# A change to a kernel

A Trainium2 kernel in raw Bass. Each change is traced through the code before it is run; then its result is given, and at the end why.

## The inputs

From the reference program:

~~~python
kernel_name = 'mk_flamingo_gated_d1_seqx_r4_ca9f71'
~~~

The reference program's inputs, by name, type and shape:

~~~text
x: float32 [4, 512, 256]
ctx_512: float32 [4, 1601, 128]
g_xattn: float32 [1]
g_ffn: float32 [1]
L0_xattn_Wk: float32 [256, 256]
L0_xattn_bk: float32 [256]
L0_xattn_Wq: float32 [256, 256]
L0_xattn_bq: float32 [256]
L0_xattn_Wv: float32 [256, 256]
L0_xattn_bv: float32 [256]
L0_xattn_Wck: float32 [128, 256]
L0_xattn_bck: float32 [256]
L0_xattn_Wcq: float32 [256, 256]
L0_xattn_bcq: float32 [256]
L0_xattn_Wcv: float32 [128, 256]
L0_xattn_bcv: float32 [256]
L0_xattn_Wp: float32 [256, 256]
L0_xattn_bp: float32 [256]
L0_ffn_sg: float32 [704, 256]
L0_ffn_su: float32 [704, 256]
L0_ffn_sd: float32 [256, 704]
L0_ffn_rg: float32 [7, 704, 256]
L0_ffn_ru: float32 [7, 704, 256]
L0_ffn_rd: float32 [7, 256, 704]
L0_ffn_wr: float32 [7, 256]
L0_ffn_rb: float32 [7]
~~~

## The kernel

This version passes the check below. Parts that the changes do not touch are left out, as marked.

~~~python
from contextlib import ExitStack
import numpy as np
import concourse.bass as bass
from concourse import mybir
F32 = mybir.dt.float32
BF16 = mybir.dt.bfloat16
U32 = mybir.dt.uint32
ACT = mybir.ActivationFunctionType
ALU = mybir.AluOpType
AX_X = mybir.AxisListType.X
P = 128
B, T, C = 4, 512, 256
# ... lines 13 to 22 left out
NE, I = 7, 704
# ... lines 24 to 47 left out
MAX_PIECES = (CROSS_PIECES[0:1] + [("tail",), ("left", 1)] + CROSS_PIECES[1:4] + [("diag",)] + CROSS_PIECES[4:11]
              + [("left", 3)] + CROSS_PIECES[11:])
NMAX = len(MAX_PIECES)
NDVE = NMAX - 1
# ... lines 52 to 54 left out
GROUPS = [[(X, 0, 0), (X, 1, 512)], [(X, 2, 0), (Y, 0, 512)], [(X, 3, 0), (X, 4, 512)], [(X, 5, 0), (Y, 1, 512)],
          [(X, 6, 0), (X, 7, 512)], [(X, 8, 0), (X, 12, 512)], [(X, 9, 0), (X, 10, 512)],
          [(X, 11, 0), (Y, 2, 512), (Y, 3, 768)]]
BUFFER = [0, 1, 2, 3, 4, 5, 2, 3]
BUF_AT = [2048, 3072, 0, 1024, 4096, 5120]
BUF_END = 6144
NG = len(GROUPS)
PHASES = [[(X, 0), (X, 1), (X, 2), (Y, 0)], [(X, 3), (X, 4), (X, 5), (Y, 1)],
          [(X, 6), (X, 7), (X, 8), (X, 12)], [(X, 9), (X, 10), (X, 11), (Y, 2), (Y, 3)]]
NPH = len(PHASES)
EXPS_BY = [2, 4, 6, NG]
MASKS_BY = [1, 2, 2, TT]
MASKED = [(0, 1), (1, 3), (2, 7), (3, 7)]
WHERE = {(c, kt): BUF_AT[BUFFER[g]] + c0 for g, grp in enumerate(GROUPS) for c, kt, c0 in grp}
NR = 4
VR = 2
NQ = 5
CROSS, SELF, REST_SUMS = (0, 1, 2), 3, 4
CPAD = CT * P
KSIZE, QSIZE = (T + CPAD) // 2, T
BACK = 2
DONE = NMAX - BACK
MAXED = NMAX + DONE
NREDUCED = NU * NDVE - (MAXED - 2)
LN_SUMS_AT, LN_STD_AT, LN_ROWS_AT = [15, 20, 20, 20], [10, 15, 15, 15], [8, 11, 11, 11]
def numbered(order):
    out, maxes, scores = [], 0, 0
    for word in order.split():
        if word == "max":
            out.append(("max", maxes))
            maxes += 1
        elif word == "score":
            out += [("score", scores, i) for i in range(len(GROUPS[scores]))]
            scores += 1
        elif word.startswith("values"):
            out.append(("values", int(word[-1])))
        else:
            out.append((word,))
    assert maxes == NMAX and scores == NG
    return out
PE_ORDER = numbered("max score max score max values3 "
                    "max score max score rows max max max values0 "
                    "max max score max score max max values1 "
                    "spare max score max score max rest values2")
FIRST_SCORES = [item for item in PE_ORDER if item[0] == "score" and item[1] < 2]
FIRST_ORDER = FIRST_SCORES + [item for item in PE_ORDER if item not in FIRST_SCORES]
ENTRIES = [item for item in PE_ORDER if item[0] in ("max", "spare", "rest")]
RING = 3
assert len(ENTRIES) % RING == 0
XN_BANK = [0, 1, 4, 5, 6, 7, 4, 5]
GH = P // D
NGRP = NU // GH
BEGUN = GH - 2
TURNS = NGRP - 1
DENS_IN, RECIP_IN, SUMS_IN, OUT_IN, RECIP_AT = 3, 4, 6, 7, 6
assert GH % NR == 0 and BEGUN >= 2
def group_of(u):
    done = u - BEGUN
    return divmod(done, GH) if 0 <= done < GH * TURNS else (None, None)
def run_steps(step):
    for u in range(NU):
# ... lines 116 to 121 stand in the diff
def width(cross, kt):
    return T if cross else T - kt * P
def program(nc, a):
    ctx = ExitStack()
    with ctx:
        def sb(name, shape, dt=F32):
            return ctx.enter_context(nc.sbuf_tensor(name, shape, dt))
        def sem(name):
            return ctx.enter_context(nc.semaphore(name))
        q_parts = nc.dram_tensor("q_parts", (NU, D, 3, 2 * T), BF16, kind="Internal").ap()
        k_parts = nc.dram_tensor("k_parts", (NU, D, 3, T + TC), BF16, kind="Internal").ap()
        o_parts = nc.dram_tensor("o_parts", (NU, NQ * VW, T), F32, kind="Internal").ap()
        recip_rows = nc.dram_tensor("recip_rows", (NGRP, 2, GH, T), F32, kind="Internal").ap()
        xn_rows = nc.dram_tensor("xn_rows", (NTOK, C), F32, kind="Internal").ap()
        ps = ctx.enter_context(nc.psum_tensor("ps", [P, 7, 512], F32))
        ps7 = ctx.enter_context(nc.psum_tensor("ps7", [P, 512], F32))
        x = sb("x", [P, NT, C])
        xnT = sb("xnT", [P, B, 2, T])
        yT = xnT[:, :, :, :].rearrange("p b k t -> p (b k) t")
        shared = sb("shared", [P, NT * C])
        xn = shared[:, :].rearrange("p (t c) -> p t c", t=NT)
        parts = [("values", NU * VT * D), ("big", B * TC), ("kst", (NR - 1) * KSIZE), ("qst", (NR - 1) * QSIZE),
                 ("vst", VR * VT * VW), ("wq", 6 * C), ("wck", C), ("wv", 2 * C), ("wcv", C), ("res", NB * 512)]
        place, end = {}, 0
        for part, n in parts:
            place[part] = (end, end + n)
            end += n
        arena = sb("arena", [P, max(end, (NE + 1) * WE)])
        def region(part):
            return arena[:, place[part][0]:place[part][1]]
        v_all = region("values").rearrange("p (u t d) -> p u t d", u=NU, t=VT)
        big = region("big")
        ctxT = big
        identb = sb("identb", [P, P], BF16)
        ident = sb("ident", [P, P])
        masks = region("qst")[:, 0:2 * P]
        wq = region("wq").rearrange("p (w k c) -> p w k c", w=3, k=2)
        wck = region("wck")
        wv = region("wv").rearrange("p (k c) -> p k c", k=2)
        wcv = region("wcv")
        wp = sb("wp", [P, 2, C])
        bqk = sb("bqk", [P, 4, 2])
        bv = sb("bv", [P, 3, C])
        gates = sb("gates", [P, 2])
        tg = sb("tg", [P, 2])
        warm = sb("warm", [P, 1])
        wr = sb("wr", [P, 2, NE])
        rb = sb("rb", [P, E8])
        desc = sb("desc", [P, E8])
        st = sb("st", [P, NT, 6])
        mv = sb("mv", [P, NT, 2])
        sd = sb("sd", [P, NT])
        rs = sb("rs", [P, NT])
        work = sb("work", [P, 3 * 1024])
        cut = work[:, :].bitcast(BF16).rearrange("p (b i t) -> p b i t", b=NB, i=3)
        res = region("res").rearrange("p (b t) -> p b t", b=NB)
        assert KSIZE + QSIZE <= 6 * T
        kst = [region("kst")[:, r * KSIZE:(r + 1) * KSIZE] for r in range(NR - 1)]
        qst = [region("qst")[:, r * QSIZE:(r + 1) * QSIZE] for r in range(NR - 1)]
        kst.append(shared[:, 0:KSIZE])
# ... lines 182 to 210 left out
        e2 = sb("e2", [P, NT])
        rd = sb("rd", [P, NT])
        weight = sb("weight", [P, TOP, NT])
        tile_expert = sb("tile_expert", [P, NSLOT], U32)
        result_row = sb("result_row", [P, NSLOT], U32)
        slot_weight = router[:, 0:NSLOT]
        rt_end = [(NE - 1) * WE]
        def rt(*shape):
            n = int(np.prod(shape))
            o = rt_end[0]
            rt_end[0] += n
            assert rt_end[0] <= NE * WE
            v = arena[:, o:o + n]
            if len(shape) == 2:
                v = v.rearrange("p (a b) -> p a b", a=shape[0])
            if len(shape) == 3:
                v = v.rearrange("p (a b c) -> p a b c", a=shape[0], b=shape[1])
            return v
        rconst = rt(ROUTE_COLS)
        before, ones, slot_of, bounds, below, tile_no, tile_begin, token_no, spare_row = [
            rconst[:, c0:c1] for c0, c1 in ROUTE_AT]
        counts = rt(NT, E8)
        ntiles = rt(E8)
        earlier = rt(E8, E8)
        start = rt(E8)
        expert_no = rt(NSLOT)
        at = rt(NT, E8)
        taken = rt(NT, E8)
        slot = rt(TOP, NT)
        slot_tile = rt(TOP, NT)
        lane = rt(TOP, NT)
        from_tile = rt(NT, NSLOT + 1)
        PARTS = 5
        row_in = rt(NT * PARTS * NSLOT // 2).bitcast(BF16).rearrange("p (t w i) -> p t w i", t=NT, w=PARTS)
        weight_part = router[:, P // 2:P // 2 + 3 * TOP * NT // 2].bitcast(BF16).rearrange("p (w k t) -> p w k t", w=3, k=TOP)
        weight_left = router[:, 0:TOP * NT].rearrange("p (k t) -> p k t", k=TOP)
        lanes = rt(2 * 4 * P)
        in_lane = lanes[:, 0:4 * P].bitcast(BF16).rearrange("p (a b c) -> p a b c", a=2, b=4)
        one_slot = lanes[:, 4 * P:4 * P + NT * NSLOT // 2].bitcast(BF16).rearrange("p (t i) -> p t i", t=NT)
        passed = lanes[:, 0:E8 * NT].rearrange("p (e t) -> p e t", e=E8)
        reached = lanes[:, E8 * NT:E8 * NT + NSLOT * (NE - 1)].rearrange("p (i e) -> p i e", i=NSLOT)
        LEAD = NT // 2
        running = lanes[:, 4 * P:4 * P + 2 * (LEAD + NT) * E8].rearrange("p (b t e) -> p b t e", b=2, t=LEAD + NT)
        table_read = lanes[:, 7 * P - 64:7 * P - 64 + PARTS * NSLOT].rearrange("p (w i) -> p w i", w=PARTS)
        table, empty, result_at = [lanes[:, 4 * P + i * NSLOT:4 * P + (i + 1) * NSLOT] for i in range(3)]
        weights = arena[:, 0:(NE + 1) * WE].rearrange("p (e w) -> p e w", e=NE + 1)
        wgus = weights[:, SHARED, 0:4 * I].rearrange("p (k i) -> p k i", k=2)
        wds = weights[:, SHARED, 4 * I:WE].rearrange("p (i c) -> p i c", i=IT)
        LENT = 3
        hT = [h.rearrange("p (i t) -> p i t", i=IT) for h in (
            arena[:, LENT * WE:LENT * WE + IT * T], shared[:, 0:IT * T], work[:, :], shared[:, 0:IT * T])]
        HT_TILES = IT * T // C
        xg = wp
        yt = bv
        QUARTER, PIECE = P // 4, C // 4
        back = bv[:, 2, 0:NSLOT]
        row_at = bv[:, 2, NSLOT:2 * NSLOT].bitcast(U32)
        xgT = work[:, 0:4 * P].rearrange("p (b k t) -> p b k t", b=2, k=2)
        hidT = work[:, 4 * P:4 * P + 2 * WHOLE * P].rearrange("p (b i t) -> p b i t", b=2, i=WHOLE)
        hid_rest = work[:, WHOLE * T:WHOLE * T + 2 * P].rearrange("p (b t) -> p b t", b=2)
        gu_of = weights[:, :, 0:4 * I].rearrange("p e (j k i) -> p e j k i", j=2, k=2)
# ... lines 272 to 278 stand in the diff
                 "first_rows rows_out took_ready counts_mm counts_out lane_ready table_mm table_out "
                 "shared_load routed_load route_load up_mm silu_done h_done rest_zeros down_mm acc_done gathered0 gathered1 xT_ready "
                 "copied up2_mm silu2_done h2_done down2_mm y_ready scattered based routed rows_ready2").split()
        S = {n: sem(n) for n in names}
        scr = [S[f"scr{i}"] for i in range(NS)]
        stack = [S[f"stack{i}"] for i in range(NR)]
        sequence = [S["x_first"], S["seq1"], S["seq2"], S["seq3"]]
        gathered = [S["gathered0"], S["gathered1"]]
        o_written = [S["o_even"], S["o_odd"]]
        rest_written = [S["rest_even"], S["rest_odd"]]
        block = ctx.enter_context(nc.Block())
        def bank_of(*item):
            return (ps[:, 4, :], ps[:, 5, :], ps7[:, :])[ENTRIES.index(item) % RING]
        rows_bank = ps[:, 6, 0:P]
        NPROJ = 6
        def proj_bank(t):
            if t >= 2 * NPROJ:
                return (ps[:, 4, 0:C], ps[:, 5, 0:C], ps[:, 6, 0:C], ps7[:, 0:C])[t % TT]
            return (ps[:, 4, 0:C], ps[:, 5, 0:C], ps7[:, 0:C], ps[:, 2, 0:C], ps[:, 3, 0:C], ps[:, 6, 0:C])[t % NPROJ]
        def xn_bank(n):
            return ps7[:, :] if XN_BANK[n] == 7 else ps[:, XN_BANK[n], :]
        def down_bank(tb, t):
            bank = (ps[:, 6, :], ps7)[t // 2] if tb == B - 1 else ps[:, 4 + t // 2, :]
            return bank[:, (t % 2) * C:(t % 2 + 1) * C]
        def up_bank(b, j):
            return ps[:, (0, 1, 2)[j] if b == 0 else (3, 5, 6)[j], :]
        def result_bank(b):
            return ps[:, 4, 0:C] if b == 0 else ps7[:, 0:C]
        def sequences(b0, b1):
            return (x[:, b0 * TT:b1 * TT, :], a["x"][b0 * T:b1 * T].rearrange("(t p) c -> p t c", p=P))
        first_cols = PREP_CHUNKS[0][1]
        first_loads = [
            (ctxT[:, 0:first_cols], a["ctxT"][:, 0:first_cols]), (wcv, a["Wcv"]), (wck, a["Wck"]),
        ]
        bias_loads = [(bqk[:, :, :], a["bqk"]), (bv[:, 1, :], a["bvp"][:, 1, :])]
        early_loads = [(ctxT[:, first_cols:TC], a["ctxT"][:, first_cols:TC])]
        weight_loads = [
            (ident[:, :], a["ident"]),
            (wq[:, 0], a["Wq"].rearrange("(k p) c -> p k c", p=P)),
            (wq[:, 1], a["Wcq"].rearrange("(k p) c -> p k c", p=P)),
            (wq[:, 2], a["Wk"].rearrange("(k p) c -> p k c", p=P)),
            (wv, a["Wv"].rearrange("(k p) c -> p k c", p=P)),
            (bv[:, 0, :], a["bvp"][:, 0, :]), (bv[:, 2, :], a["bvp"][:, 2, :]),
        ]
        mask_loads = [(masks, a["masks"]), (gates[:, :], a["gates"])]
        late_loads = [
            (wp[:, :, :], a["Wp"].rearrange("(k p) c -> p k c", p=P)),
            (wr[:, :, :], a["wrT"].rearrange("(k p) e -> p k e", p=P)), (rb[:, :], a["rb"]), (desc[:, :], a["desc"]),
        ]
        later_loads = []
        for b in range(1, B):
            later_loads.append((*sequences(b, b + 1), sequence[b]))
            for c0, c1 in ((b * TC, b * TC + TC // 2), (b * TC + TC // 2, (b + 1) * TC)):
                later_loads.append((ctxT[:, c0:c1], a["ctxT"][:, c0:c1], sequence[b]))
            if b == 1:
                later_loads += [(*load, S["masks_load"]) for load in mask_loads]
            if b == B - 2:
                later_loads += [(*load, S["late"]) for load in late_loads]
        FIRST_LOADS, BIASES, EARLY, LOADED, MASKS, LATE = [16 * len(l) for l in (
            first_loads, bias_loads, early_loads, weight_loads, mask_loads, late_loads)]
        def mixed(some, others):
            return [p for _, p in sorted([((i + 0.5) / len(l), p) for l in (some, others) for i, p in enumerate(l)])]
        contexts = [mixed([("split", b, 3, hf, c0, c1) for hf in range(2) for c0, c1 in PREP_CHUNKS],
                          [("value", b, t) for t in range(TT, VT)]) for b in range(B)]
        own = [mixed([("split", b, t, hf, 0, T) for t in range(3) for hf in range(2)],
                     [("value", b, t) for t in range(TT)]) for b in range(B)]
        turns = [[("turn", b, k) for k in range(2)] for b in range(B)]
        sections = [contexts[0][:FIRST_AHEAD] + turns[0] + contexts[0][FIRST_AHEAD:FIRST_AHEAD + TURN_AHEAD]]
        for b in range(B):
            rest = contexts[b][FIRST_AHEAD + TURN_AHEAD if b == 0 else AHEAD:] + (contexts[b + 1][:AHEAD] if b < B - 1 else [])
            section = mixed(rest, own[b])
# ... lines 350 to 357 stand in the diff
                split_of[n] = len(split_of)
        NSPLIT = len(split_of)
        NPREP = 7
        def prep_bank(n):
            return ps[:, (n - len(pieces)) % NPREP, :]
        def prep_clear(eng, bank):
            eng.wait_ge(S["prep_freed"], len(pieces) - NPREP + bank + 1)
        SWITCH = min(s for n, s in split_of.items() if n >= len(sections[0]) + len(sections[1]))
        LOAD_AFTER = [*range(5), *range(6, 6 + 2 * (len(later_loads) - 8), 2)]
        LOAD_AFTER += [max(SWITCH, LOAD_AFTER[-1]) + 6 + 2 * i for i in range(3)]
        def cut_slot(s):
            if s % NS < NB:
                return cut[:, s % NS, :, :]
            at = (0 if s >= SWITCH else B - 1) * TC + (s % NS - NB) * (3 * T // 2)
            return ctxT[:, at:at + 3 * T // 2].bitcast(BF16).rearrange("p (i t) -> p i t", i=3)
        def res_slot(s):
            if s % NS < NB:
                return res[:, s % NS, :]
            b = 0 if s >= SWITCH else B - 1
            return xnT[:, b, s % NS - NB, :]
        def uses(k, before):
            return len(range(k, before, NS))
        FIRST = 1 + max(s for n, s in split_of.items() if pieces[n][1] == 0)
        begin = [min(n for n, p in enumerate(pieces) if p[0] != "max" and p[1] == b) for b in range(B)]
        turn_end = {b: 1 + max(n for n, p in enumerate(pieces) if p[:2] == ("turn", b)) for b in range(B)}
        turn_at = [turn_end[b] - 2 for b in range(B)]
        ROWS_AT = pieces.index(("max", 0, NMAX - 1)) + 8
        REST_OF_FIRST = min(n for n, p in enumerate(pieces) if p[0] == "split" and p[4] >= first_cols
                            or p[0] == "value" and p[2] >= TT and (p[2] - TT + 1) * P > first_cols)
        SETUP = turn_end[1]
        BIAS_AT = []
        for n in split_of:
            if len(BIAS_AT) < NT and n > max(SETUP + 12, turn_at[len(BIAS_AT) // TT]):
                BIAS_AT.append(n)
        assert len(BIAS_AT) == NT
        def scratch(b, t, hf, c0, c1):
            dst, at = ((q_parts, 0), (q_parts, T), (k_parts, 0), (k_parts, T))[t]
            u0 = b * H + hf * (H // 2)
            return dst[u0:u0 + H // 2, :, :, at + c0:at + c1].rearrange("u d i c -> (u d) i c")
        def place_of(t):
            return (0, 1, 2) if t < 2 else (2, 1, 0)
        @block.sync
        def _(sp):
            for dst, src in first_loads:
                sp.dma_start(dst, src).then_inc(S["first_load"], 16)
            for dst, src in bias_loads:
                sp.dma_start(dst, src).then_inc(S["bias_load"], 16)
            for dst, src in early_loads:
                sp.dma_start(dst, src).then_inc(S["early"], 16)
            dst, src = sequences(0, 1)
            sp.dma_start(dst, src).then_inc(S["x_first"], 16)
            for dst, src in weight_loads:
                sp.dma_start(dst, src).then_inc(S["loaded"], 16)
            RUNS = ((0, 48), (48, 80), (80, 96))
            def stack_load(u, r, run, q):
                d0, d1 = RUNS[run]
                n = (d1 - d0) // D
                if q:
                    dst = qst[r][d0:d1, :, :].rearrange("p i t -> p (i t)")
                    src = q_parts[bass.ds(u, 1), :, 0:n, :]
                else:
# ... lines 419 to 426 left out
            for n, p in enumerate(pieces):
                if p[0] != "split":
                    continue
                _, b, t, hf, c0, c1 = p
                s = split_of[n]
                i = s - (FIRST + NB)
                if i == 0:
# ... lines 434 to 436 left out
                    sp.wait_ge(S["setup_done"], 1)
                if 0 <= i < len(first_stacks):
                    stack_load(*first_stacks[i])
                sp.wait_ge(S["split_done"], s + 1)
                sp.dma_start(scratch(b, t, hf, c0, c1), cut_slot(s)[:, :, 0:c1 - c0]).then_inc(scr[s % NS], 16)
                if s == LOAD_AFTER[-3]:
                    for k in range(NB, NS):
                        sp.wait_ge(scr[k], 16 * uses(k, SWITCH))
# ... lines 445 to 520 left out
            for b in range(B):
                sp.wait_ge(S["ln_done"], NT + TT * (b + 1))
# ... lines 523 to 547 left out
        def _(pe):
# ... lines 549 to 552 left out
            def max_product(v, r, c, out):
# ... lines 554 to 557 left out
                if kind == "cross":
                    _, qt, j = MAX_PIECES[c]
# ... lines 560 to 598 left out
            for _ in range(WARM):
                pe.matmul(ps7[:, 0:P], mcols[:, :], mcols[:, :], start=True, stop=True)
            pe.wait_ge(S["first_load"], FIRST_LOADS)
            for n, p in enumerate(pieces):
                bk = prep_bank(n)
                if n >= NPREP:
                    pe.wait_ge(S["prep_freed"], n - NPREP + 1)
                b = p[1]
                if n == REST_OF_FIRST:
                    pe.wait_ge(S["early"], EARLY)
# ... lines 609 to 612 left out
                if p[0] == "max":
                    _, v, c = p
                    if v == 0 and c == 0:
                        pe.wait_ge(S["pool_chain"], 3 * NR)
                        pe.wait_ge(S["setup_done"], 1)
                    if c == 0:
                        pe.wait_ge(stack[v], 96)
                    mm = max_product(v, v, c, bk)
                elif p[0] == "turn":
                    if p[2] == 0:
                        pe.wait_ge(S["loaded"], LOADED)
                        pe.wait_ge(S["ln_done"], TT * (b + 1))
                    mm = layer_turn(bk, b, p[2])
                elif p[0] == "split":
                    _, _, t, hf, c0, c1 = p
                    if t < 3:
                        pe.wait_ge(S["prep_freed"], turn_end[b])
                        for k in range(2):
                            mm = pe.matmul(bk, wq[:, t, k, hf * P:(hf + 1) * P], xnT[:, b, k, :],
                                           start=(k == 0), stop=(k == 1))
                    else:
                        mm = pe.matmul(bk[:, 0:c1 - c0], wck[:, hf * P:(hf + 1) * P],
                                       ctxT[:, b * TC + c0:b * TC + c1], start=True, stop=True)
                else:
                    t = p[2]
                    if t < TT:
                        for k in range(2):
                            mm = pe.matmul(bk[:, 0:C], xnT[:, b, k, t * P:(t + 1) * P], wv[:, k, :],
                                           start=(k == 0), stop=(k == 1))
                    else:
                        k0 = (t - TT) * P
                        kn = min(P, TC - k0)
                        mm = pe.matmul(bk[0:kn, 0:C], ctxT[:, b * TC + k0:b * TC + k0 + kn], wcv[:, :],
                                       start=True, stop=True)
                mm.then_inc(S["prep_mm"], 1)
            def score(u, r, g, i):
                cross, kt, c0 = GROUPS[g][i]
                bk = ps[:, 2 * (g % 2) + c0 // 512, :]
                o0 = c0 % 512
                w = width(cross, kt)
                if cross:
                    mm = pe.matmul(bk[:, 0:w], kst[r][0:KROWS + MROWS, T + kt * P:T + (kt + 1) * P],
                                   qst[r][0:KROWS + MROWS, 1, :], start=True, stop=True)
                else:
                    mm = pe.matmul(bk[:, o0:o0 + w], kst[r][0:KROWS + MROWS, kt * P:(kt + 1) * P],
# ... lines 658 to 722 left out
            def logits():
                pe.wait_ge(S["wr_ready"], 1)
                pe.wait_ge(S["xn_freed"], 2 * B)
                for k in range(2):
                    for b in range(B):
                        mm = pe.matmul(ps7[VW * b:VW * (b + 1), :], wr_cols[:, k, :], xnT[:, b, k, :],
# ... lines 729 to 735 left out
            pe.wait_ge(S["late"], LATE)
            pe.wait_ge(S["max_red"], NREDUCED)
            pe.wait_ge(S["rows_evac"], NU)
            def project(b, t0=0, t1=TT):
                pe.wait_ge(S["y_done"], 2 * b + 2)
                for t in range(b * TT + t0, b * TT + t1):
                    bk = proj_bank(t)
# ... lines 743 to 748 left out
                    for k in range(2):
                        mm = pe.matmul(bk, xnT[:, b, k, (t - b * TT) * P:(t - b * TT + 1) * P], wp[:, k, :], start=(k == 0), stop=(k == 1))
                    mm.then_inc(S["proj_mm"], 1)
            def turn_xn(b):
                pe.wait_ge(S["ln_done"], NT + TT * (b + 1))
# ... lines 754 to 759 left out
            def shared_up(tb, it0=0, it1=IT):
                for it in range(it0, it1):
# ... lines 762 to 766 left out
                    for j, w0 in enumerate((it * P, I + REST + it * P) if it < WHOLE else (it * P,)):
                        for k in range(2):
                            mm = pe.matmul(ps[:, 2 * (k0 % 2) + j, :], wgus[:, k, w0:w0 + P],
                                           xnT[:, tb, k, :], start=(k == 0), stop=(k == 1))
# ... lines 771 to 830 left out
            def turn(i, b):
# ... lines 832 to 855 left out
            logits()
            shared_up(1, 2, 3)
            turn_logits()
            shared_up(1, 3, IT)
            pe.wait_ge(S["route_load"], 16)
            count_tokens()
            shared_down(0)
            shared_up(2)
            fill_table(0)
            shared_down(1)
            shared_up(3)
            fill_table(1)
            shared_down(2)
            shared_down(3)
            pe.wait_ge(S["routed_load"], 16 * 9 * NE)
            up_main(0, 0, 0)
            up_main(0, 0, 1)
            up_last(0, 0)
            e = expert_of(NSLOT - 1)
            pe.wait_ge(S["acc_done"], B)
            turn(1, 1)
            turn(2, 0)
            for i in range(1, NSLOT // 2 - 1):
                turn(i * 2 + 1, 1)
                turn(i * 2 + 2, 0)
            up_main(NSLOT - 1, 1, 0)
            e_before = expert_of(NSLOT - 2)
            up_main(NSLOT - 1, 1, 1)
            for half in range(2):
                down(NSLOT - 2, 0, e_before, half)
            up_last(NSLOT - 1, 1)
            for half in range(2):
                down(NSLOT - 1, 1, e, half)
        @block.scalar
        def _(act):
            def deviations(k, b0, b1):
                act.wait_ge(S["std_ready"], k)
                act.activation(sd[:, b0 * TT:b1 * TT], sd[:, b0 * TT:b1 * TT], ACT.Sqrt).then_inc(S["sqrt_done"], 1)
            def first_part(n):
                _, b, t, hf, c0, c1 = pieces[n]
                s = split_of[n]
                act.wait_ge(S["prep_mm"], n + 1)
                if s >= NS:
                    act.wait_ge(scr[s % NS], 16 * (s // NS))
                act.activation(cut_slot(s)[:, place_of(t)[0], 0:c1 - c0], prep_bank(n)[:, 0:c1 - c0], ACT.Identity,
                               bias=bqk[:, t, hf:hf + 1]).then_inc(S["hi_done"], 1)
            def second_part(n):
                _, b, t, hf, c0, c1 = pieces[n]
                s = split_of[n]
                act.wait_ge(S["prep_freed"], n + 1)
                act.activation(cut_slot(s)[:, place_of(t)[1], 0:c1 - c0], res_slot(s)[:, 0:c1 - c0], ACT.Copy
                               ).then_inc(S["mid_done"], 1)
            def rows_out(v, out):
                act.wait_ge(S["rows_tr"], v + 1)
                if v:
                    act.wait_ge(S["rows_ready"], v * 16)
                act.activation(rowst[:, :], out[0:MROWS * 2 * TT, 0:P], ACT.Copy).then_inc(S["rows_evac"], 1)
            def rows_load(v, r):
                act.wait_ge(S["rows_evac"], v + 1)
                act.dma_start(qst[r][KROWS:KROWS + MROWS, :, :].rearrange("p i t -> p (i t)"), rowst[:, :]
                              ).then_inc(S["rows_ready"], 16)
# ... lines 917 to 925 stand in the diff
                    rows_out(0, ps7)
                    rows_load(0, 0)
                for b in range(B):
                    if n < turn_at[b] - LN_STD_AT[b] <= n_next:
                        deviations(1 + b, b, b + 1)
                        if b == B - 1:
                            act.activation(warm[:, :], gates[:, 0:1], ACT.Exp)
                if n < SETUP + 7 <= n_next:
                    act.wait_ge(S["masks_load"], MASKS)
                    act.activation(tg[:, :], gates[:, :], ACT.Tanh).then_inc(S["tanh_done"], 1)
            second_part(splits[-1])
            def diag_out(u):
                act.wait_ge(S["max_mm"], u * NMAX + (BACK + DIAG + 1))
                act.wait_ge(S["diag_max"], u + 2)
                act.activation(router[:, 0:T], bank_of("max", BACK + DIAG), ACT.Copy).then_inc(S["diag_in"], 1)
            def rest_out(u):
                act.wait_ge(S["pv_done"], u * NPH + 3)
                if u >= 2:
                    act.wait_ge(rest_written[u % 2], 16 * (u // 2))
                act.activation(restsb[u % 2][P - VW:P, :], bank_of("rest")[P - VW:P, :], ACT.Copy).then_inc(S["rest_evac"], 1)
            def sums_out(u):
                v = u - 1
                act.wait_ge(S["pv_done"], u * NPH)
                if v >= 2:
                    act.wait_ge(o_written[v % 2], 16 * (v // 2))
                act.activation(osb[v % 2], ps[:, 6, :], ACT.Copy).then_inc(S["o_evac"], 1)
            def step(u, r, prev, nxt, nxt2, group=None, h=None):
                for g in range(NG):
                    act.wait_ge(S["qk_done"], u * NG + (g + 1))
                    if g == 2 and prev:
                        act.wait_ge(S["pv_done"], u * NPH)
                    if g == 2 and u == 0:
                        for k in range(NB, NS):
                            act.wait_ge(scr[k], 16 * uses(k, NSPLIT))
                    if g == 6:
                        act.wait_ge(S["pv_done"], u * NPH + 2)
                    n = sum(width(c, kt) for c, kt, _ in GROUPS[g])
                    c0 = BUF_AT[BUFFER[g]]
                    act.activation(pr[:, c0:c0 + n],
                                   ps[:, 2 * (g % 2):2 * (g % 2) + 2, :].rearrange("p b n -> p (b n)")[:, 0:n],
                                   ACT.Exp, scale=SCALE).then_inc(S["exp_done"], 1)
                    if g == 1 and prev:
                        if u == 1:
                            for k in range(NB):
                                act.wait_ge(scr[k], 16 * uses(k, NSPLIT))
                        sums_out(u)
                    if g == 1 and nxt:
                        rows_out(u + 1, rows_bank)
                    if g == 2 and nxt:
                        rows_load(u + 1, (r + 1) % NR)
                    if g == 3 and nxt2:
                        diag_out(u)
                rest_out(u)
            run_steps(step)
            sums_out(NU)
            act.wait_ge(S["o_evac"], NU)
            for q in range(NQ):
                src, row = (restsb[(NU - 1) % 2], P - VW + D) if q == REST_SUMS else (osb[(NU - 1) % 2], VW * q + D)
                act.dma_start(den[P - D:P, q, :], src[row:row + 1, :].rearrange("a (d t) -> a d t", t=DW)
                              ).then_inc(S["den_in"], 16)
            def xn_out(b):
                for n in (2 * b, 2 * b + 1):
                    act.wait_ge(S["xn_turned"], n + 1)
                    act.activation(xnT[:, b, n % 2, :], xn_bank(n), ACT.Copy).then_inc(S["xn_freed"], 1)
# ... lines 990 to 1016 left out
            act.activation(logit_rows, ps7[:, :], ACT.Copy).then_inc(S["logits_out"], 1)
# ... lines 1018 to 1021 left out
            act.activation(running[:, 0, LEAD:, :].rearrange("p t e -> p (t e)"), ps[:, 6, NT * E8:2 * NT * E8], ACT.Copy
# ... lines 1023 to 1026 left out
            act.activation(table_read.rearrange("p w i -> p (w i)"), ps7[:, 0:PARTS * NSLOT], ACT.Copy).then_inc(S["table_out"], 1)
            def expert_of(i):
                return act.value_load(tile_expert[0:1, bass.ds(i, 1)], min_val=0, max_val=NE - 1)
            def copy_main(e, j):
                act.activation(gu[:, j:j + 1, :, :], gu_of[:, bass.ds(e, 1), j, :, 0:HALF * P], ACT.Copy).then_inc(S["copied"], 1)
            def copy_last(e):
                w = HALF * P
                act.activation(gu_last[:, :, 0:P + REST].unsqueeze(1), gu_of[:, bass.ds(e, 1), 0, :, w:I], ACT.Copy)
                act.activation(gu_last[:, :, P + REST:2 * P].unsqueeze(1), gu_of[:, bass.ds(e, 1), 1, :, w + P:I], ACT.Copy)
                act.activation(gu_last[:, :, 2 * P:3 * P].unsqueeze(1), gu_of[:, bass.ds(e, 1), 1, :, w:w + P], ACT.Copy
                               ).then_inc(S["copied"], 1)
            def turn(i, b, ahead=True):
# ... lines 1039 to 1056 left out
            turn(0, 0)
            for i in range(NSLOT // 2 - 1):
                turn(i * 2 + 1, 1)
                turn(i * 2 + 2, 0)
            turn(NSLOT - 1, 1, ahead=False)
        @block.gpsimd
        def _(pool):
# ... lines 1064 to 1087 left out
            for n, p in enumerate(pieces):
                if p[0] != "split":
                    continue
                _, b, t, hf, c0, c1 = p
                s = split_of[n]
                w = c1 - c0
                if s:
                    pool.wait_ge(S["split_done"], s)
                for v in range(2):
                    if n_before < pieces.index(("max", v, DIAG)) + 7 <= n:
                        diag_mask(v)
                n_before = n
                pool.wait_ge(S["mid_done"], s + 1)
                pool.tensor_tensor(cut_slot(s)[:, place_of(t)[2], 0:w], res_slot(s)[:, 0:w],
                                   cut_slot(s)[:, place_of(t)[1], 0:w], ALU.subtract).then_inc(S["split_done"], 1)
                if n in BIAS_AT:
                    tile = BIAS_AT.index(n)
                    pool.wait_ge(S["bias_gated"], 1)
                    pool.wait_ge(S["ln_done"], (tile // TT + 1) * TT)
                    pool.wait_ge(S["split_done"], s + 1)
# ... lines 1108 to 1130 left out
            def outputs(j):
# ... lines 1132 to 1139 left out
                pool.nop(nofuse=True).then_inc(S["parts_free"], 1)
# ... lines 1141 to 1164 left out
            for v in range(2):
                if n_before < pieces.index(("max", v, DIAG)) + 7:
                    diag_mask(v)
            pool.wait_ge(S["prep_freed"], len(pieces))
# ... lines 1169 to 1171 left out
            pool.nop(nofuse=True).then_inc(S["parts_free"], 1)
# ... lines 1173 to 1208 left out
        def _(dve):
# ... lines 1210 to 1218 left out
            def variances(t0, t1):
# ... lines 1220 to 1222 left out
                dve.tensor_scalar(sd[:, t0:t1], mv[:, t0:t1, 1], EPS, None, ALU.add).then_inc(S["std_ready"], 1)
            def scale_rows(t):
                dve.tensor_scalar(xn[:, t, :], x[:, t, :], mv[:, t, 0:1], rs[:, t:t + 1],
                                  ALU.subtract, ALU.mult).then_inc(S["ln_done"], 1)
# ... lines 1227 to 1238 left out
            def reduce_piece(u, c):
                dve.wait_ge(S["max_mm"], u * NMAX + (c + 1))
# ... lines 1241 to 1243 left out
                dve.wait_ge(S["diag_masked"], v + 1)
                if v:
                    dve.wait_ge(S["m_all"], v)
                dve.tensor_reduce(mx[:, 0, :, 2], diag, AX_X, ALU.max).then_inc(S["diag_max"], 1)
            def max_parts(v, i):
                if i == 0:
                    if v:
                        dve.wait_ge(S["max_red"], (v + 1) * NDVE - (MAXED - 2))
                        dve.wait_ge(S["m_split"], v)
                    dve.wait_ge(S["diag_max"], v + 1)
                    dve.tensor_reduce(mneg[:, :, :], mx[:, :, :, :], AX_X, ALU.max).then_inc(S["m_all"], 1)
                if i == 1:
                    dve.wait_ge(S["m_all"], v + 1)
                    dve.tensor_scalar(mparts[:, 0, :, :], mneg[:, :, :], -1.0, None, ALU.mult).then_inc(S["m_hi"], 1)
                if i == 2:
                    dve.wait_ge(S["m_hi"], v + 1)
                    dve.scalar_tensor_tensor(out=mparts[:, 1, :, :], in0=mneg[:, :, :], scalar=-1.0,
                                             in1=mparts[:, 0, :, :], op0=ALU.mult, op1=ALU.subtract
                                             ).then_inc(S["m_split"], 1)
            dve.wait_ge(S["bias_load"], BIASES)
            dve.wait_ge(S["pool_chain"], 1)
            dve.wait_ge(S["mcols_clear"], 1)
            dve.wait_ge(S["mx_clear"], 1)
            for n, p in enumerate(pieces):
                bk = prep_bank(n)
                b = p[1]
                for later in range(B):
                    ahead, t0 = turn_at[later] - n, later * TT
                    if ahead == LN_SUMS_AT[later]:
                        dve.wait_ge(sequence[later], 48 if later else 16)
                    if 0 <= LN_SUMS_AT[later] - ahead < TT:
                        row_sums(t0 + LN_SUMS_AT[later] - ahead, t0 + LN_SUMS_AT[later] - ahead + 1)
                    if ahead == LN_STD_AT[later]:
                        variances(t0, t0 + TT)
                    if ahead == LN_ROWS_AT[later]:
                        dve.wait_ge(S["sqrt_done"], 1 + later)
                        link(dve.reciprocal(rs[:, t0:t0 + TT], sd[:, t0:t0 + TT]))
                    if 0 <= LN_ROWS_AT[later] - ahead < TT:
                        scale_rows(t0 + LN_ROWS_AT[later] - ahead)
                if n == SETUP:
                    dve.wait_ge(S["loaded"], LOADED)
                    dve.wait_ge(S["masks_load"], MASKS)
                    dve.tensor_copy(identb[:, :], ident[:, :]).then_inc(S["setup_done"], 1)
                if n == SETUP + 12:
                    dve.wait_ge(S["tanh_done"], 1)
                    dve.tensor_scalar(bv[:, 2, :], bv[:, 2, :], tg[:, 0:1], None, ALU.mult).then_inc(S["bias_gated"], 1)
                dve.wait_ge(S["prep_mm"], n + 1)
                if p[0] == "max":
                    _, v, c = p
                    if (v, c) == (0, NMAX - 1):
                        diag_reduce(0)
                    if c == DIAG:
                        if v:
                            dve.wait_ge(S["diag_max"], v)
                        dve.tensor_copy(router[:, 0:T], bk).then_inc(S["diag_in"], 1)
                        dve.wait_ge(S["diag_in"], v + 1)
                        dve.nop().then_inc(S["prep_freed"], 1)
                    else:
                        reduce_bank(v, c, bk).then_inc(S["prep_freed"], 1)
                    if (v, c) == (0, NMAX - 1):
                        dve.wait_ge(S["prep_freed"], n + 1)
# ... lines 1305 to 1313 stand in the diff
                    dve.wait_ge(S["hi_done"], s + 1)
                    if s >= NS:
                        dve.wait_ge(S["split_done"], s - NS + 1)
                    dve.scalar_tensor_tensor(out=res_slot(s)[:, 0:c1 - c0], in0=bk[:, 0:c1 - c0],
                                             scalar=bqk[:, t, hf:hf + 1], in1=cut_slot(s)[:, place_of(t)[0], 0:c1 - c0],
                                             op0=ALU.add, op1=ALU.subtract).then_inc(S["prep_freed"], 1)
                else:
                    t = p[2]
                    kn = CTAIL if t == VT - 1 else P
                    dve.tensor_tensor(v_all[0:kn, b * H:(b + 1) * H, t, :],
                                      bk[0:kn, 0:C].rearrange("p (h d) -> p h d", h=H),
                                      bv[0:kn, 0 if t < TT else 1, :].rearrange("p (h d) -> p h d", h=H),
                                      ALU.add).then_inc(S["prep_freed"], 1)
            def reciprocals(j):
                dve.wait_ge(S["den_sum"], j + 1)
                dve.reciprocal(recip[:, :, :], den[:, 2:4, :]).then_inc(S["recip_done"], 1)
            def step(u, r, prev, nxt, nxt2, group=None, h=None):
                for c in range(NMAX):
                    if c == 0 and nxt:
                        diag_reduce(u + 1)
                    if c != BACK + DIAG and (nxt if c < BACK else nxt2):
                        reduce_piece(u, c)
                    if c == BACK - 1 and nxt:
                        for i in range(3):
                            max_parts(u + 1, i)
                    if c == RECIP_AT and h == RECIP_IN:
                        reciprocals(group)
            run_steps(step)
            def shared_hidden(tb, it0=0, it1=IT):
                for it, (i0, m) in [*enumerate(SHARED_CUTS)][it0:it1]:
                    k0 = tb * IT + it
                    dve.wait_ge(S["silu_done"], k0 + 1)
                    up = ps[0:m, 2 * (k0 % 2) + 1, :] if it < WHOLE else ps[m:2 * m, 2 * (k0 % 2), :]
                    h = hT[tb][0:m, it, :]
                    dve.tensor_tensor(h, h, up, ALU.mult).then_inc(S["h_done"], 1)
            dve.wait_ge(S["late"], LATE)
            link(dve.memset(wr_cols[:, :, :], 0.0))
            dve.tensor_copy(wr_cols[:, :, 0:NE], wr[:, :, :]).then_inc(S["wr_ready"], 1)
            dve.wait_ge(S["x_biased"], NT)
            def tail_stats(t):
                dve.wait_ge(S["x2_ready"], t + 1)
                if t % TT < TT - 1:
                    dve.bn_stats(st[:, t, :], x[:, t, :])
                else:
                    link(dve.bn_stats(st[:, t, :], x[:, t, :]))
                    variances(t + 1 - TT, t + 1)
            def tail_scale(t):
                if t % TT == 0:
                    dve.wait_ge(S["sqrt_done"], 1 + B + t // TT)
                    link(dve.reciprocal(rs[:, t:t + TT], sd[:, t:t + TT]))
                scale_rows(t)
            def residual(t):
                dve.wait_ge(S["proj_mm"], t + 1)
                dve.scalar_tensor_tensor(out=x[:, t, :], in0=proj_bank(t), scalar=tg[:, 0:1], in1=x[:, t, :],
                                         op0=ALU.mult, op1=ALU.add).then_inc(S["x2_ready"], 1)
            def residual_stats(b, begun=0):
                t0 = b * TT
                for t in range(t0, t0 + TT):
                    if t >= t0 + begun:
                        residual(t)
                    if t > t0:
# ... lines 1375 to 1398 left out
            dve.wait_ge(S["late"], LATE)
# ... lines 1400 to 1530 left out
            def turn(i, b, first):
# ... lines 1532 to 1553 left out
            turn(1, 1, True)
            turn(2, 0, True)
            for i in range(1, NSLOT // 2 - 1):
                turn(i * 2 + 1, 1, False)
                turn(i * 2 + 2, 0, False)
# ... lines 1559 to 1562 left out
def kernel(**inputs):
# ... lines 1564 to 1579 left out
        for it, (i0, m) in enumerate(cuts):
# ... lines 1581 to 1589 left out
    arrays = {
# ... lines 1591 to 1593 left out
        "bqk": np.stack([i[n].reshape(2, P).T for n in ("bq", "bcq", "bk", "bck")], axis=1),
# ... lines 1595 to 1609 left out
~~~

## The check

Each version is built for the chip and then run in the instruction-level simulator with its race detector on. The run must end, and the outputs must be finite and agree with the reference within bounds. A version can fail by a data race, a semaphore race, a deadlock, NaN or inf, wrong values, a read of memory that it has not written, or a refusal by the build. The simulator fills memory that was never written with NaN and refuses most reads of bytes that still belong to an earlier tile. The race detector takes semaphore waits and drains, with what follows from them, as order. Queue order serves between TensorE's matmuls and transposes, except in the row-tile case below; on another engine it does not order a compute instruction's write after an earlier compute instruction's read, whatever the distance. It also counts as data races, when nothing orders them, two engines on one PSUM bank and 32-partition quadrant, reads included; two matmuls from different row tiles of one tiling mode into one bank and quadrant; and two Pool instructions in which different Q7 cores both read or both write the same 16 partitions, the cores being counted from each operand's start partition. A wait on an engine's compute instruction covers its earlier compute instructions. Most reads of SBUF or PSUM bytes last written under another tensor's name are refused, padding included.

## Change 1, to the kernel above

~~~diff
--- before.py
+++ after.py
@@ -116,6 +116,7 @@
         step(u, u % NR, u > 0, u + 1 < NU, u + 2 < NU, *group_of(u))
 FIRST_AHEAD = 16
 AHEAD = 10
+MAX_AHEAD = 4
 WARM = 28
 TURN_AHEAD = 4
 PREP_CHUNKS = [(0, 401), (401, 801), (801, 1201), (1201, 1601)]
@@ -272,7 +273,7 @@
         HALF = WHOLE - 1
         gu = weights[:, SHARED, 0:4 * HALF * P].rearrange("p (j k i) -> p j k i", j=2, k=2)
         gu_last = weights[:, SHARED, 4 * HALF * P:4 * I].rearrange("p (k i) -> p k i", k=2)
-        names = ("loaded first_load bias_load early late masks_load x_first seq1 seq2 seq3 setup_done ln_done std_ready sqrt_done prep_mm prep_freed hi_done mid_done "
+        names = ("turn_out loaded first_load bias_load early late masks_load x_first seq1 seq2 seq3 setup_done ln_done std_ready sqrt_done prep_mm prep_freed hi_done mid_done "
                  "split_done scr0 scr1 scr2 scr3 scr4 scr5 stack0 stack1 stack2 stack3 v_ready qk_done exp_done pv_done max_mm max_red diag_in diag_masked diag_max mx_clear mcols_clear "
                  "m_all m_hi m_split rows_tr rows_evac rows_ready masked o_evac o_even o_odd rest_evac rest_even rest_odd parts_free den_in num_in den_half den_sum den_third num_half num_third num_sum recip_done recip_out recip_in y_cross y_self y_done dve_chain "
                  "pool_chain proj_mm xn_turned xn_freed x2_ready tanh_done bias_gated x_biased wr_ready logits_mm logits_out logits_turned gap_ready exp2_done "
@@ -350,8 +351,9 @@
             if b < B - 1:
                 section = section[:-TURN_AHEAD] + turns[b + 1] + section[-TURN_AHEAD:]
             sections.append(section)
-        pieces = sections[0] + sections[1] + sections[2] + mixed(
-            sections[3] + sections[4], [("max", c // NMAX, c % NMAX) for c in range(MAXED)])
+        last = sections[3] + sections[4]
+        pieces = sections[0] + sections[1] + sections[2] + last[:MAX_AHEAD] + mixed(
+            last[MAX_AHEAD:], [("max", c // NMAX, c % NMAX) for c in range(MAXED)])
         split_of = {}
         for n, p in enumerate(pieces):
             if p[0] == "split":
@@ -917,9 +919,18 @@
             act.wait_ge(S["mcols_clear"], 1)
             act.activation(warm[:, :], mcols[:, 0:1], ACT.Sqrt)
             act.wait_ge(S["bias_load"], BIASES)
+            def turned_out(n):
+                _, b, k = pieces[n]
+                act.wait_ge(S["prep_mm"], n + 1)
+                if b == B - 1:
+                    act.wait_ge(S["split_done"], SWITCH)
+                act.activation(xnT[:, b, k, :], prep_bank(n), ACT.Copy).then_inc(S["turn_out"], 1)
             splits = sorted(split_of)
             first_part(splits[0])
             for n, n_next in zip(splits, splits[1:]):
+                for m in range(n + 1, n_next):
+                    if pieces[m][0] == "turn":
+                        turned_out(m)
                 first_part(n_next)
                 second_part(n)
                 if n < ROWS_AT <= n_next:
@@ -1305,9 +1316,8 @@
                         for i in range(3):
                             max_parts(0, i)
                 elif p[0] == "turn":
-                    if b == B - 1:
-                        dve.wait_ge(S["split_done"], SWITCH)
-                    dve.tensor_copy(xnT[:, b, p[2], :], bk).then_inc(S["prep_freed"], 1)
+                    dve.wait_ge(S["turn_out"], 2 * b + p[2] + 1)
+                    dve.nop().then_inc(S["prep_freed"], 1)
                 elif p[0] == "split":
                     _, _, t, hf, c0, c1 = p
                     s = split_of[n]
~~~

### Trace

1. Hunks in order.
 - `MAX_AHEAD = 4` is a new constant.
 - `names` gains the semaphore `turn_out`.
 - `pieces` puts `last[:4]` ahead of the mix with the max pieces, so indices in the last part shift (`turn_at[3]`, `ROWS_AT`, bank numbers).
 - On ScalarE, `turned_out(n)` copies `prep_bank(n)` (PSUM) into `xnT[:, b, k, :]` and increments `turn_out`. It is called for turns lying between two splits.
 - On VectorE, the turn branch loses its copy and its `split_done >= SWITCH` wait. It becomes a wait on `turn_out` and a `nop` that increments `prep_freed`.

2. Is every turn visited by ScalarE? The loop covers only indices strictly between neighbouring splits.
 - With `PREP_CHUNKS` of four and two halves, `contexts[0]` has 8 splits. 1601 context tokens give 13 values.
 - Sorting the keys puts splits at 1, 3, 6, 9, 11, 14, 17, 19 of 21.
 - `FIRST_AHEAD = 16` puts turns[0] at pieces 16 and 17, after split 14. The context split at 17 becomes piece 19.
 - Hence `range(15, 19)` holds both. Later turns sit before the last four pieces of a section, with more splits after them. Turns[3] is in `sections[3]`, and `sections[4]` follows with splits.
 - All eight turns are met once and in order, so `2 * b + p[2] + 1` gives 1 to 8, matching ScalarE's increments.

3. Can ScalarE and VectorE wait on each other at the first turn?
 - At piece 16 ScalarE has issued `first_part(14)` but not `second_part(14)`. It waits `prep_mm >= 17`.
 - TensorE needs `prep_freed >= 10`, `loaded`, and `ln_done >= 4`.
 - VectorE issues `scale_rows` at indices 8 to 11 (`turn_at` 16 less 8). That needs `sqrt_done >= 1`.
 - `deviations(1, 0, 1)` is issued when `n < 6 <= n_next`, so at `n_next = 6`, before `turned_out(16)`. VectorE supplies `std_ready` at index 6 before that piece's own waits.
 - VectorE piece 14 needs only `hi_done`, already produced. Nothing VectorE needs up to piece 16 comes from `second_part(14)`. No cycle.

4. The last turn adds `act.wait_ge(S["split_done"], SWITCH)`. Pool's `split_done` needs `mid_done` from ScalarE itself, so could this block for ever?
 - When a turn after split n is reached, second parts of all splits before n have been issued, so `split_done` can reach `split_of[n]`.
 - `SWITCH` is the first split of `sections[2]`. Turns[3] is near the end of `sections[3]`, a dozen or more splits later. The wait is reachable.

5. Does the piece shift break the statistics of sequence 3?
 - `LN_STD_AT` 15 and `LN_ROWS_AT` 11 mean VectorE stops at `turn_at - 11` for `sqrt_done`.
 - At that point `prep_freed` equals `turn_at - 11`, and TensorE can run to about `turn_at - 5`. A split must therefore lie in `turn_at - 15` to `turn_at - 5`.
 - The section order has splits every two or three pieces. Mixing about 50 pieces with about 30 max pieces stretches this to roughly five or six, so a window of eleven holds one.
 - The exact value of `NMAX` depends on left-out lines; the margin does not look sensitive to it.

6. What of the max pieces themselves? They start four pieces later, so `stack[0] >= 96` and `setup_done` are met more easily.
 - `diag_masked` is needed by VectorE at `("max", 0, NMAX - 1)`, about nine maxes, some two dozen pieces, after the diagonal piece.
 - Pool masks at the first split from seven pieces after it. A ScalarE turn delays one second part only until that turn's matmul, which needs nothing from the mask at that distance.
 - The `BIAS_AT` assertion needs four splits after `turn_at[3]`; `sections[4]` alone has more.

7. Who touches `xnT[:, b]`, now that ScalarE writes it?
 - For b = 3, `res_slot(s)` used it for `s < SWITCH`: VectorE writes, ScalarE and Pool reads. Pool's subtract is last, and `split_done >= SWITCH` covers it and, through `mid_done`, ScalarE's own read.
 - TensorE's splits wait `prep_freed >= turn_end[b]`. VectorE's `nop` follows `turn_out`, which follows the ScalarE write. Value pieces reading `xnT` come in the section after the one that holds their turns; their bank wait alone is `n - NPREP + 1`, but TensorE queue order places them behind an own split that has waited, since `own` begins with a split (key 0.083 against 0.125).
 - VectorE later writes `xnT[:, 0]` as a result slot, after its own waits on `turn_out`.

8. PSUM: ScalarE reads `prep_bank(m)` while VectorE waits at piece m. TensorE reuses that bank at m + 7, after `prep_freed >= m + 1`. No second engine is on the bank. An ACTIVATE from PSUM into fp32 SBUF over 512 columns is legal, and Copy is in every table set, so the Sqrt and Exp tables stay valid.

9. The `nop` deserves suspicion. The Trainium skill's PSUM page says that an increment on a sequencer `nop` can fire while earlier engine work is in flight.
 - Before turn 16, VectorE's piece 15 is a `tensor_tensor` that also increments `prep_freed`. `turn_out >= 1` implies only `prep_mm >= 17`, hence `prep_freed >= 10` or so, not 16. On the chip the `nop` could raise the count to 16 in place of piece 15, releasing TensorE piece 22 onto that bank.
 - The diagonal branch of the passing code waits on `diag_in`, its own copy, before a like `nop`; here there is no such wait on VectorE's own work.
 - The stated check says that a wait on an engine's compute instruction covers its earlier compute instructions, and a `nop` on VectorE's queue is such an instruction. Under that rule, `prep_freed >= 16` or 17 covers piece 15. Whether the detector treats the `nop`'s increment as ordered after the previous one is not settled by the printed lines.

10. Weighing: counts, banks, deadlock paths and the `xnT` ownership close. The one open fault is the `nop` sharing `prep_freed` with an unfinished VectorE instruction; if reported it would be a semaphore race. The riskiest new access is ScalarE's write of `xnT[:, 3]`, closed by `act.wait_ge(S["split_done"], SWITCH)` and, for readers, by `dve.wait_ge(S["turn_out"], 2 * b + p[2] + 1)`. The forecast is a pass, with a semaphore race as the main alternative.

Verdict before the run: it passes the check (chance of passing: 62 in 100).

### Result

The version failed with a semaphore race.

~~~text
SemaphoreRace: DVE (I-17764) increments semaphore 116:prep_freed from 16 to 17 and is not ordered after PE (I-1258)'s wait for it >= 13, which can be met by DVE (I-17754) (incremented it to 13) and also by this update: on hardware the wait may pass after either.
~~~

## Trying a fix

Step 9 found it: the message's 16-to-17 update is the `nop` of turn piece 16, TensorE's wait for 13 is piece 19's, and I-17754 is piece 12's increment. `turn_out` proves only `prep_mm >= 17`; the `nop` must follow VectorE's own `n` earlier increments.

~~~diff
--- before.py
+++ after.py
@@ -1318,4 +1318,5 @@
                 elif p[0] == "turn":
                     dve.wait_ge(S["turn_out"], 2 * b + p[2] + 1)
+                    dve.wait_ge(S["prep_freed"], n)
                     dve.nop().then_inc(S["prep_freed"], 1)
                 elif p[0] == "split":
~~~

Each piece before n adds exactly one to `prep_freed`, so the new wait holds the `nop` behind all n increments, including those that TensorE's wait counted. It needs only VectorE work already issued, whose producers do not wait on this `nop`, so it brings no cycle. The ScalarE copy and its bank remain covered by `turn_out`. The remaining risk is a second fault in the shifted last section, hidden by this early race; the counts there leave room. Chance of passing: 86 in 100.

The patched version passed the check.

The pass confirms that the added wait closes the race and that the check finds no second fault behind it; it was not run on a chip. The patch cures the fault. The `nop`, and what VectorE issues after it, now waits until VectorE's earlier pieces have finished; the ScalarE copy stays. "`turn_out` proves only `prep_mm >= 17`" is false: `second_part(11)`, issued before that copy, also waits `prep_freed >= 12`. The diagonal branch's `nop` is already guarded by the wait on `diag_in`; Pool's `nop`s follow left-out lines, and the change does not touch them.

## Why change 1 failed

The Trainium skill's PSUM page decides the case: a `nop` runs on the sequencer, so its increment is no completion signal for earlier engine work. Before the change, the turn's increment sat on VectorE's own `tensor_copy`, an engine instruction in a FIFO queue. A chip can be harmed too, by an overwritten bank or a `PSUM_COLLISION` as that page describes, though whether the timing occurs there is not run.

The trace in hindsight. Step 9 reached the fault and then let it go. Its sentence that a `nop` on VectorE's queue "is such an instruction", so that a wait on it covers piece 15, is false. It then left the detector's view of the `nop` open, and forecast a pass on it. The PSUM page it had just cited answers that, and the diagonal branch, which waits `dve.wait_ge(S["diag_in"], v + 1)` on its own copy before its `nop`, showed the missing guard.

Its bound of "10 or so" was also loose. The bank wait of TensorE piece 16 gives 10, but `act.wait_ge(S["prep_freed"], n + 1)` in `second_part(11)` gives 12, which makes 13 the first wait exposed.

Step 8 holds for the turn banks it names: a count of m + 1 needs the increment of turn m or of a later piece, and each of those is issued behind the wait on `turn_out`. It did not look at the banks of the pieces just before the turn, where `prep_freed >= k + 1` no longer proves that piece k had finished. Step 10 is therefore false where it says that counts and banks close, and it should have ranked the race first.

Step 5 is false where it says that the exact value of `NMAX` depends on left-out lines: the printed `PE_ORDER` holds 16 times "max", and `numbered` asserts that this equals `NMAX`. That makes `MAXED` 30, as the step assumed.

To carry over. When an engine instruction's increment of a shared counting semaphore moves to a `nop`, check it against each `>=` wait that it could meet in place of an increment which that wait counts: it must be ordered after that wait, or after the increments which that wait counts. Where only that queue raises the semaphore, as here, a wait on the same queue for all its earlier increments of that semaphore is enough; a wait on another engine's semaphore serves only as far as what that engine had itself waited for brings that order.
